# A change to a kernel

A Trainium2 kernel in Tile for eight cores. Each change is traced through the code before it is run; then its result is given, and at the end why.

## The inputs

From the reference program:

~~~python
kernel_name = 'mk_perceiver_d1_seqx_r2_7d2ef6'
~~~

The reference program's inputs, by name, type and shape, before any split over the cores:

~~~text
x: bfloat16 [8, 64, 512]
ctx_768: bfloat16 [8, 1601, 384]
L0_xattn_Wq: bfloat16 [512, 512]
L0_xattn_bq: bfloat16 [512]
L0_xattn_Wk: bfloat16 [512, 384]
L0_xattn_bk: bfloat16 [512]
L0_xattn_Wv: bfloat16 [512, 384]
L0_xattn_bv: bfloat16 [512]
L0_xattn_Wo: bfloat16 [512, 512]
L0_xattn_bo: bfloat16 [512]
L0_attn_Wq: bfloat16 [512, 512]
L0_attn_bq: bfloat16 [512]
L0_attn_Wk: bfloat16 [512, 512]
L0_attn_bk: bfloat16 [512]
L0_attn_Wv: bfloat16 [512, 512]
L0_attn_bv: bfloat16 [512]
L0_attn_Wo: bfloat16 [512, 512]
L0_attn_bo: bfloat16 [512]
L0_ffn_Wg: bfloat16 [8, 512]
L0_ffn_We: bfloat16 [8, 512, 512]
L0_ffn_be: bfloat16 [8, 512]
~~~

## The kernel

This version passes the check below.

~~~python
import concourse.bass as bass
import concourse.tile as tile
from concourse import mybir
from concourse.masks import make_identity
BF = mybir.dt.bfloat16
F32 = mybir.dt.float32
I32 = mybir.dt.int32
A = mybir.AluOpType
AF = mybir.ActivationFunctionType
PE = mybir.EngineType.PE
AX = mybir.AxisListType
NKV, D, T = 1601, 512, 64
SCALE = 1.0 / float(32.0 ** 0.5)
NT = 13
REM = NKV - 128 * (NT - 1)
CH = [0, 256, 768, 1280, 1536, NKV]
CORES = ("core_a", "core_b", "hbm")
def input_shard_spec():
    return {"x": (CORES, None, None), "ctx_768": (CORES, None, None)}
def msz(jt):
    return 128 if jt < NT - 1 else REM
def kernel(tc, ins, outs):
    nc = tc.nc
    out = outs[0]
    x, ctx = ins["x"], ins["ctx_768"]
    mm = nc.tensor.matmul
    def acc(o, l, r, start=False, stop=False, **kw):
        mm(o, l, r, start=start, stop=stop, skip_group_check=True, **kw)
    with (
        tc.sbuf_pool(name="const", bufs=1) as cp,
        tc.sbuf_pool(name="small", bufs=1) as sp,
        tc.sbuf_pool(name="pt", bufs=7) as ptp,
        tc.psum_pool(name="psO", bufs=1) as psO,
        tc.psum_pool(name="psK", bufs=2) as psK,
    ):
        nc.scalar.preload_act_table_set("natural_log_exp_and_others")
        warm = cp.tile([128, 512], BF, name="warm")
        nc.vector.memset(warm[:], 0.0)
        ident = cp.tile([128, 128], BF, name="ident")
        make_identity(nc, ident[:])
        xP = cp.tile([128, 256], BF, name="xP")
        for h in range(2):
            nc.gpsimd.dma_start(out=xP[64 * h:64 * h + 64, :], in_=x[0, :, 256 * h:256 * h + 256])
        rows = cp.tile([1, 512], BF, name="rows")
        bvr = cp.tile([128, 512], BF, name="bvr")
        nc.gpsimd.dma_start(out=rows[0:1, :], in_=ins["L0_xattn_bk"][:].unsqueeze(0))
        bqr = cp.tile([128, 256], BF, name="bqr")
        nc.vector.memset(bqr[:], 0.0)
        wkT = cp.tile([128, 3, 512], BF, name="wkT")
        wvT = cp.tile([128, 3, 512], BF, name="wvT")
        wqT = cp.tile([128, 4, 512], BF, name="wqT")
        ctxT = cp.tile([128, 3, 1616], BF, name="ctxT")
        wkn = cp.tile([128, 4, 384], BF, name="wkn")
        for q in range(2):
            nc.sync.dma_start(out=wkn[:, 2 * q:2 * q + 2, :],
                              in_=ins["L0_xattn_Wk"][256 * q:256 * q + 256, :].rearrange("(m p) c -> p m c", p=128))
        def ctx_load(c):
            hi = CH[c + 1] if c < 3 else 1600
            nc.sync.dma_start_transpose(out=ctxT[:, :, CH[c]:hi], in_=ctx[0, CH[c]:hi, :])
        ctx_load(0)
        ctx_load(1)
        nc.sync.dma_start_transpose(out=wqT[:], in_=ins["L0_xattn_Wq"][:, :])
        nc.sync.dma_start_transpose(out=wvT[:], in_=ins["L0_xattn_Wv"][:, :])
        ctx_load(2)
        ctx_load(3)
        w = {}
        for k in ["L0_xattn_Wo", "L0_attn_Wk", "L0_attn_Wv", "L0_attn_Wq", "L0_attn_Wo"]:
            w[k] = cp.tile([128, 4, 512], BF, name=k)
            nc.sync.dma_start_transpose(out=w[k][:], in_=ins[k][:, :])
        weT = []
        for e in range(8):
            t = cp.tile([128, 4, 512], BF, name=f"weT{e}")
            nc.sync.dma_start_transpose(out=t[:], in_=ins["L0_ffn_We"][e, :, :])
            weT.append(t)
        sel = cp.tile([128, 2, 64], BF, name="sel")
        nc.gpsimd.tensor_tensor(sel[:], ident[:, 0:2].unsqueeze(2).broadcast_to([128, 2, 64]),
                                ident[:, 2:3].unsqueeze(2).broadcast_to([128, 2, 64]), op=A.add)
        ones = cp.tile([128, 128], BF, name="ones")
        nc.vector.memset(ones[:], 1.0)
        eps = cp.tile([128, 1], F32, name="eps")
        nc.vector.memset(eps[:], 1e-5)
        mone = cp.tile([128, 1], F32, name="mone")
        nc.vector.memset(mone[:], -1.0)
        ez = cp.tile([128, 1], F32, name="ez")
        nc.vector.memset(ez[:], 1e-6)
        prow = cp.tile([128, 4, 256], BF, name="prow")
        nc.vector.memset(prow[:], 0.0)
        nc.vector.memset(prow[0:3, 1, :], 1.0)
        rowq = cp.tile([2, 512], BF, name="rowq")
        nc.vector.memset(rowq[:], 1.0)
        be = cp.tile([128, 512], BF, name="be")
        nc.gpsimd.memset(be[:], 0.0)
        cwT = cp.tile([128, 64], BF, name="cwT")
        cws = cp.tile([128, 128], BF, name="cws")
        nc.gpsimd.memset(cws[:], 0.0)
        wg = cp.tile([8, 512], BF, name="wg")
        nc.gpsimd.dma_start(out=bqr[0:2, :], in_=ins["L0_xattn_bq"][:].rearrange("(h c) -> h c", h=2))
        nc.gpsimd.dma_start(out=bvr[:], in_=ins["L0_xattn_bv"][:].partition_broadcast(128))
        with nc.allow_non_contiguous_dma("one row of ctx"):
            for k in range(3):
                nc.gpsimd.dma_start(
                    out=ctxT[:, k, 1600:1601],
                    in_=ctx[0, 1600:1601, 128 * k:128 * k + 128].rearrange("o p -> p o"),
                )
        V = cp.tile([128, NT, 512], BF, name="V")
        for i, k in enumerate(["L0_xattn_bo", "L0_attn_bk", "L0_attn_bv", "L0_attn_bo"]):
            nc.gpsimd.dma_start(out=prow[0:2, i, :], in_=ins[k][:].rearrange("(h c) -> h c", h=2))
        nc.gpsimd.dma_start(out=rowq[0:1, :], in_=ins["L0_attn_bq"][:].unsqueeze(0))
        nc.gpsimd.dma_start(out=be[0:8, :], in_=ins["L0_ffn_be"][:, :])
        nc.gpsimd.dma_start(out=wg[:], in_=ins["L0_ffn_Wg"][:, :])
        nc.gpsimd.memset(cwT[64:128, :], 0.0)
        vo = cp.tile([128, 8, 2, 32], BF, name="vo")
        nc.gpsimd.memset(vo[:, :, 1, :], 1.0)
        KT = cp.tile([128, 4, NKV], BF, name="KT")
        qT = cp.tile([128, 4, 64], BF, name="qT")
        bT = cp.tile([128, 4], F32, name="bT")
        wgT = cp.tile([128, 4, 8], BF, name="wgT")
        fin = cp.tile([128, 256], BF, name="fin")
        flag = cp.tile([1, 1], I32, name="flag")
        def filler(dst, n, cols=128):
            for _ in range(n):
                acc(dst, warm[:, 0:128], warm[:, 0:cols], start=True, stop=True)
        def stats(src):
            st = sp.tile([128, 2, 6], F32, name="st")
            nc.vector.bn_stats(st[:, 0, :], src)
            nc.vector.tensor_copy(st[0:64, 1, :], st[64:128, 0, :])
            nc.vector.tensor_copy(st[64:128, 1, :], st[0:64, 0, :])
            mv = sp.tile([128, 2], F32, name="mv")
            nc.vector.bn_aggr(mv[:], st[:])
            rs = sp.tile([128, 1], F32, name="rs")
            lv = sp.tile([128, 1], F32, name="lv")
            nc.scalar.activation(lv[:], mv[:, 1:2], AF.Ln, bias=eps[:], scale=1.0)
            nc.scalar.activation(rs[:], lv[:], AF.Exp, scale=-0.5)
            return mv, rs, lv
        def turn(tp, xn):
            for c in range(2):
                nc.tensor.transpose(tp[:, c, :, :], xn[:, 128 * c:128 * c + 128], ident[:])
        def ktiles(xT):
            return [xT[:, kt % 2, kt // 2, :] for kt in range(4)]
        def centred(src, mv, name):
            xc = sp.tile([128, src.shape[-1]], BF, name=name)
            nc.vector.tensor_scalar(xc[:], src, mv[:, 0:1], None, op0=A.subtract)
            return xc
        def diagonal(rs):
            dg = sp.tile([128, 128], BF, name="dg")
            nc.vector.tensor_scalar_mul(dg[:], ident[:], rs[:])
            return dg
        def turn_scaled(xc, dg, dst):
            for c in range(2):
                mm(dst[c][:], xc[:, 128 * c:128 * c + 128], dg[:], start=True, stop=True)
            xT = sp.tile([128, 2, 2, 64], BF, name="xT")
            nc.vector.tensor_copy(xT[:, 0].rearrange("p h s -> p (h s)"), dst[0][:])
            nc.scalar.copy(xT[:, 1].rearrange("p h s -> p (h s)"), dst[1][:])
            return xT
        turn_of = [0]
        def proj_tile(shape):
            turn_of[0] += 1
            return psO.tile(shape, F32, name="O1") if turn_of[0] % 3 == 0 else psK.tile(shape, F32, name="kp")
        def kproj(c, ms, act=False, pool=None, mid=None):
            n = CH[c + 1] - CH[c]
            shape = [128, len(ms), 512 // len(ms)]
            ps = pool.tile(shape, F32, name="kp") if pool else proj_tile(shape)
            for q, m in enumerate(ms):
                for k in range(3):
                    mm(ps[:, q, 0:n], wkT[:, k, 128 * m:128 * m + 128], ctxT[:, k, CH[c]:CH[c] + n], start=(k == 0), stop=(k == 2))
            if mid is not None:
                mid()
            dst = KT[:, ms[0]:ms[-1] + 1, CH[c]:CH[c] + n]
            if act:
                nc.scalar.activation(dst[:, 0], ps[:, 0, 0:n], AF.Identity, bias=bT[:, ms[0]:ms[0] + 1], scale=1.0)
            elif len(ms) == 1:
                nc.vector.tensor_scalar_add(dst[:, 0], ps[:, 0, 0:n], bT[:, ms[0]:ms[0] + 1])
            else:
                nc.vector.tensor_tensor(dst, ps[:, :, 0:n], bT[:, ms[0]:ms[-1] + 1].unsqueeze(2).broadcast_to([128, len(ms), n]), op=A.add)
        def vproj(jt):
            n = msz(jt)
            ps = proj_tile([128, 512])
            for k in range(3):
                mm(ps[0:n, :], ctxT[:, k, 128 * jt:128 * jt + n], wvT[:, k, :], start=(k == 0), stop=(k == 2))
            nc.vector.tensor_tensor(V[0:n, jt, :], ps[0:n, :], bvr[0:n, :], op=A.add)
        PT = {}
        PP, PS = {}, {}
        def pair_sum(g):
            PS[g] = cp.tile([128, 4, 256], BF, name=f"ps{g}")
            nc.vector.tensor_tensor(PS[g][:], PP[g][:, 0], PP[g][:, 1], op=A.add)
        def scores(g, pool):
            jts = [jt for jt in (2 * g, 2 * g + 1) if jt < NT]
            s = pool.tile([128, 4, 2, 256], F32, name="s")
            p = ptp.tile([128, 2, 4, 256], BF, name="p")
            for half, jt in enumerate(jts):
                n = msz(jt)
                for m in range(4):
                    for b in range(4):
                        mm(s[0:n, b, half, 64 * m:64 * m + 64], KT[32 * b:32 * b + 32, m, 128 * jt:128 * jt + n],
                           qT[32 * b:32 * b + 32, m, :], start=True, stop=True, tile_position=(32 * b, 0))
                PT[jt] = p[0:n, half]
            for half, jt in enumerate(jts):
                n = msz(jt)
                step = 256 if jt < NT - 1 else 128
                for c in range(0, 256, step):
                    nc.scalar.activation(p[0:n, half, :, c:c + step], s[0:n, :, half, c:c + step], AF.Exp, scale=SCALE)
            PP[g] = p
        def pv(O, jt, b, m, p):
            acc(O[32 * b:32 * b + 32, 64 * m:64 * m + 64], V[0:msz(jt), jt, 128 * m + 32 * b:128 * m + 32 * b + 32], p,
                start=(jt == 0 and m == 0), stop=(jt == NT - 1), tile_position=(0, 32 * b))
        def den(Z, jt, b, m0, m1, p, start):
            acc(Z[32 * b:32 * b + 32, 64 * m0:64 * m1], ones[0:msz(jt), 0:32], p,
                start=start, stop=(jt == NT - 1), tile_position=(0, 32 * b))
        def residual():
            R = psK.tile([128, 256], F32, name="kp")
            acc(R[:], ident[:], xP[:], start=True)
            acc(R[:], sel[:], prow[:, 0, :])
            return R
        def recip_den(Z):
            ld = sp.tile([128, 256], F32, name="ld")
            rd = [sp.tile([128, 128], F32, name=f"rd{c}") for c in range(2)]
            nc.scalar.activation(ld[:], Z[:], AF.Ln)
            for c in range(2):
                nc.scalar.activation(rd[c][:], ld[:, 128 * c:128 * c + 128], AF.Exp, scale=-1.0)
            return ld, rd
        def normalise(O, rd):
            ob = sp.tile([128, 256], BF, name="ob")
            for c in range(2):
                sl = slice(128 * c, 128 * c + 128)
                nc.vector.tensor_tensor(ob[:, sl], O[:, sl], rd[c][:], op=A.mult)
            return ob
        def tail(R, ob, ld, sc, psY, check):
            woT = w["L0_xattn_Wo"]
            for m in range(4):
                for h in range(2):
                    acc(R[64 * h:64 * h + 64, :], ob[:, 64 * m:64 * m + 64], woT[:, m, 256 * h:256 * h + 256], stop=(m == 3))
            Kp = psO.tile([128, 256], F32, name="O0")
            Vp = psO.tile([128, 256], F32, name="O1")
            Qp = [psY.tile([128, 2, 64], F32, name="y2"), psK.tile([128, 2, 64], F32, name="kp")]
            acc(Kp[:], sel[:], prow[:, 1, :], start=True)
            acc(Vp[:], sel[:], prow[:, 2, :], start=True)
            for g in range(4):
                acc(Qp[g // 2][:, g % 2, :], rowq[0:2, 128 * g:128 * g + 128], ones[0:2, 0:64], start=(g % 2 == 0))
            filler(sc[:, 0:128], 14)
            mv, rs, lv = stats(R[:])
            xc = centred(R[:], mv, "xc")
            xT = ktiles(turn_scaled(xc, diagonal(rs), [psY.tile([128, 128], F32, name=f"y{c}") for c in range(2)]))
            acc(R[:], sel[:], prow[:, 3, :])
            wq2, wk2, wv2, wo2 = (w["L0_attn_" + k] for k in ("Wq", "Wk", "Wv", "Wo"))
            for k in (0, 2, 1, 3):
                for h in range(2):
                    acc(Kp[64 * h:64 * h + 64, :], xT[k], wk2[:, k, 256 * h:256 * h + 256], stop=(k == 3))
            for k in range(4):
                for h in range(2):
                    acc(Vp[64 * h:64 * h + 64, :], xT[k], wv2[:, k, 256 * h:256 * h + 256], stop=(k == 3))
            for g in range(4):
                for k in range(4):
                    acc(Qp[g // 2][:, g % 2, :], wq2[:, k, 128 * g:128 * g + 128], xT[k], stop=(k == 3))
            ek = sp.tile([128, 256], F32, name="ek")
            eq = sp.tile([128, 256], F32, name="eq")
            okm = sp.tile([128, 1], F32, name="okm")
            okb = sp.tile([128, 1], BF, name="okb")
            if check:
                nc.vector.tensor_reduce(okm[:], ld[:], axis=AX.X, op=A.max, apply_absolute_value=True)
                nc.vector.tensor_scalar(okb[:], okm[:], 46.0, None, op0=A.is_le)
            phk = sp.tile([128, 256], BF, name="phk")
            phq = sp.tile([128, 256], BF, name="phq")
            nc.scalar.activation(ek[:], Kp[:], AF.Exp, bias=mone[:], scale=1.0)
            nc.scalar.copy(vo[:, :, 0, :], Vp[:].rearrange("p (g e) -> p g e", e=32))
            nc.vector.scalar_tensor_tensor(phk[:], ek[:], 1.0, Kp[:], op0=A.min, op1=A.max)
            for c in range(2):
                sl = slice(128 * c, 128 * c + 128)
                nc.scalar.activation(eq[:, sl], Qp[c][:].rearrange("p g s -> p (g s)"), AF.Exp, bias=mone[:], scale=1.0)
            kv = [psY.tile([128, 2, 64], F32, name=f"y{h}") for h in range(2)]
            for g in range(2):
                for b in range(4):
                    for h in range(2):
                        mm(kv[h][32 * b:32 * b + 32, g, :], phk[64 * h:64 * h + 64, 128 * g + 32 * b:128 * g + 32 * b + 32],
                           vo[64 * h:64 * h + 64, 4 * g + b, :, :], start=True, stop=True, tile_position=(64 * h, 32 * b))
            kvs = [sp.tile([128, 2, 64], BF, name=f"kvs{h}") for h in range(2)]
            for c in range(2):
                nc.scalar.copy(kvs[c][:], kv[c][:])
            for c in range(2):
                sl = slice(128 * c, 128 * c + 128)
                nc.vector.scalar_tensor_tensor(phq[:, sl], eq[:, sl], 1.0, Qp[c][:].rearrange("p g s -> p (g s)"), op0=A.min, op1=A.max)
            filler(sc[:, 0:128], 8)
            dnp = [psO.tile([128, 2, 64], F32, name="O0"), psY.tile([128, 2, 64], F32, name="y0")]
            nmp = psO.tile([128, 256], F32, name="O1")
            for n in (1, 0):
                for g in range(4):
                    dst = dnp[g // 2][:, g % 2, :] if n else nmp[:, 64 * g:64 * g + 64]
                    for b in range(4):
                        sl = slice(32 * b, 32 * b + 32)
                        mm(dst[sl], kvs[g // 2][sl, g % 2, 32 * n:32 * n + 32],
                           phq[sl, 64 * g:64 * g + 64], start=True, stop=True, tile_position=(32 * b, 32 * b))
            if check:
                okp = psY.tile([1, 1], F32, name="y1")
                mm(okp[:], ones[:, 0:1], okb[:], start=True, stop=True)
            dn = sp.tile([128, 256], F32, name="dn")
            o2 = sp.tile([128, 256], BF, name="o2")
            half = [slice(128 * c, 128 * c + 128) for c in range(2)]
            for c in range(2):
                nc.scalar.activation(dn[:, half[c]], dnp[c][:].rearrange("p g s -> p (g s)"), AF.Ln, bias=ez[:], scale=1.0)
            for c in range(2):
                nc.scalar.activation(dn[:, half[c]], dn[:, half[c]], AF.Exp, scale=-1.0)
                nc.vector.tensor_tensor(o2[:, half[c]], nmp[:, half[c]], dn[:, half[c]], op=A.mult)
            if check:
                nc.vector.tensor_copy(flag[:], okp[:])
            filler(sc[:, 0:128], 12)
            for k in range(4):
                for h in range(2):
                    acc(R[64 * h:64 * h + 64, :], o2[:, 64 * k:64 * k + 64], wo2[:, k, 256 * h:256 * h + 256], stop=(k == 3))
            Y = {}
            for es, tag in (((0, 1), "y0"), ((2, 3), "y1")):
                yt = psY.tile([128, 2, 256], F32, name=tag)
                for q, e in enumerate(es):
                    Y[e] = yt[:, q, :]
            sc2 = psO.tile([128, 512], F32, name="O0")
            good = nc.values_load(flag[0:1, 0:1], min_val=0, max_val=128) if check else None
            filler(sc2[:, 0:128], 13)
            mv, rs, lv = stats(R[:])
            xh = [centred(R[:, half[c]], mv, f"xh{c}") for c in range(2)]
            xl = sp.tile([128, 256], BF, name="xl")
            for c in range(2):
                nc.vector.scalar_tensor_tensor(xl[:, half[c]], R[:, half[c]], mv[:, 0:1], xh[c][:], op0=A.subtract, op1=A.subtract)
            hp = [psY.tile([128, 2, 64], BF, name=f"y{2 + c}") for c in range(2)]
            hT = sp.tile([128, 2, 2, 64], BF, name="hT")
            lp = psO.tile([128, 2, 2, 64], BF, name="O1")
            lT = sp.tile([128, 2, 2, 64], BF, name="lT")
            for c in range(2):
                nc.tensor.transpose(hp[c][:], xh[c][:], ident[:])
                nc.scalar.copy(hT[:, c], hp[c][:])
            sd = sp.tile([128, 1], F32, name="sd")
            nc.scalar.activation(sd[:], lv[:], AF.Exp, scale=0.5)
            x2 = sp.tile([128, 256], F32, name="x2")
            nc.scalar.copy(x2[:], R[:])
            xT = ktiles(hT)
            G = psO.tile([128, 8], F32, name="O0")
            def gate(part):
                l = ktiles((hT, lT)[part])
                for k in range(4):
                    for h in range(2):
                        acc(G[64 * h:64 * h + 64, :], l[k], wgT[:, k, :], start=(part == 0 and k == 0), stop=(part == 1 and k == 3))
            def expert(e, dst, l, start, ks=(0, 2, 1, 3)):
                for k in ks:
                    for h in range(2):
                        acc(dst[64 * h:64 * h + 64, :], l[k], weT[e][:, k, 256 * h:256 * h + 256], start=(start and k == 0), stop=(k == 3))
            expert(0, Y[0], xT, True, (0, 2))
            turn(lp, xl)
            nc.vector.tensor_copy(lT[:], lp[:])
            expert(0, Y[0], xT, True, (1, 3))
            gate(0)
            gate(1)
            mx = sp.tile([128, 8], F32, name="mx")
            nc.vector.max(mx[:], G[:])
            gap = sp.tile([128, 1], F32, name="gap")
            nc.vector.tensor_tensor(gap[:], mx[:, 1:2], mx[:, 0:1], op=A.subtract)
            ge = [sp.tile([128, 8], F32, name=f"ge{q}") for q in range(2)]
            for q in range(2):
                nc.vector.tensor_scalar(ge[q][:], G[:], mx[:, q:q + 1], None, op0=A.is_ge)
            w2 = sp.tile([128, 1], F32, name="w2")
            nc.scalar.activation(w2[:], gap[:], AF.Exp, scale=rs[:])
            cw = sp.tile([128, 8], F32, name="cw")
            cwu = sp.tile([128, 8], BF, name="cwu")
            cwf = sp.tile([128, 8], F32, name="cwf")
            d2 = sp.tile([128, 1], F32, name="d2")
            nc.vector.scalar_tensor_tensor(cwu[:], ge[0][:], w2[:], ge[1][:], op0=A.max, op1=A.mult)
            nc.vector.scalar_tensor_tensor(cwf[:], ge[0][:], w2[:], ge[1][:], op0=A.max, op1=A.mult)
            nc.vector.tensor_scalar(d2[:], w2[:], 1.0, sd[:], op0=A.add, op1=A.mult)
            nc.vector.reciprocal(d2[:], d2[:])
            nc.scalar.activation(cw[:], cwf[:], AF.Copy, scale=d2[:])
            for e in range(1, 3):
                expert(e, Y[e], xT, True)
            bcw = [psY.tile([128, 64], F32, name="y2"), psY.tile([128, 3, 64], F32, name="y3")]
            for q in range(4):
                mm(bcw[q > 0][:, q - 1, :] if q else bcw[0][:], cwu[:, 4 + q:5 + q].broadcast_to([128, 128]), ident[:, 0:64], start=True, stop=True)
            bcs = sp.tile([128, 3, 64], BF, name="bcs")
            xs = {}
            def weigh(e, row):
                xs[e] = sp.tile([128, 4, 64], BF, name=f"xs{e}")
                nc.vector.tensor_tensor(xs[e][:], hT[:].rearrange("p c h s -> p (c h) s"),
                                        row.unsqueeze(1).broadcast_to([128, 4, 64]), op=A.mult)
            tm = {}
            for e in (1, 3):
                tm[e] = sp.tile([128, 256], F32, name=f"tm{e}")
            expert(3, Y[3], xT, True)
            S = [psK.tile([128, 128], F32, name="kp") for c in range(2)]
            weigh(4, bcw[0][:])
            nc.scalar.copy(bcs[:], bcw[1][:])
            nc.scalar.activation(cws[:, 0:8], cwu[:], AF.Copy, scale=sd[:])
            ct = psO.tile([64, 64], F32, name="O1")
            ya = sp.tile([128, 256], F32, name="ya")
            nc.vector.scalar_tensor_tensor(ya[:], Y[0], cw[:, 0:1], x2[:], op0=A.mult, op1=A.add)
            for e in (3, 1):
                nc.scalar.activation(tm[e][:], Y[e], AF.Copy, scale=cw[:, e:e + 1])
            weigh(5, bcs[:, 0, :])
            weigh(6, bcs[:, 1, :])
            weigh(7, bcs[:, 2, :])
            nc.vector.scalar_tensor_tensor(ya[:], Y[2], cw[:, 2:3], ya[:], op0=A.mult, op1=A.add)
            nc.gpsimd.tensor_tensor(tm[1][:], tm[1][:], tm[3][:], op=A.add)
            def weighed(e, c, ks=range(4)):
                for k in ks:
                    for h in range(2):
                        acc(S[c][64 * h:64 * h + 64, :], xs[e][:, 2 * (k % 2) + k // 2, :],
                            weT[e][:, k, 256 * h + 128 * c:256 * h + 128 * c + 128], start=(e == 4 and k == 0), stop=(e == 7 and k == 3))
            for e in range(4, 7):
                for k in range(4):
                    for c in range(2):
                        weighed(e, c, [k])
                if e == 4:
                    mm(ct[:], cws[:, 0:64], ident[:, 0:64], start=True, stop=True)
                    nc.scalar.copy(cwT[0:64, :], ct[:])
                if e == 6:
                    for c in range(2):
                        for h in range(2):
                            acc(S[c][64 * h:64 * h + 64, :], cwT[:], be[:, 256 * h + 128 * c:256 * h + 128 * c + 128])
            for c in range(2):
                weighed(7, c)
            for c in range(2):
                sl = slice(128 * c, 128 * c + 128)
                nc.vector.tensor_tensor(ya[:, sl], ya[:, sl], tm[1][:, sl], op=A.add)
            for c in range(2):
                sl = slice(128 * c, 128 * c + 128)
                nc.vector.scalar_tensor_tensor(fin[:, sl], S[c][:], d2[:], ya[:, sl], op0=A.mult, op1=A.add)
            return good
        def exact(O, Z, psY):
            for t in range(2):
                for b in range(4):
                    mx4 = sp.tile([128, 4], F32, name="mx4")
                    nmx = sp.tile([128, 1], F32, name="nmx")
                    pn = sp.tile([128, 1616], BF, name="pn")
                    pt2 = sp.tile([128, NT, 128], BF, name="pt2")
                    ch = []
                    for c in range(4):
                        n = min(512, NKV - 512 * c)
                        st = psY.tile([128, 512], F32, name=f"y{c}")
                        for a in range(2):
                            mm(st[64 * a:64 * a + 64, 0:n], qT[32 * b:32 * b + 32, 2 * t + a, :],
                               KT[32 * b:32 * b + 32, 2 * t + a, 512 * c:512 * c + n], start=True, stop=True, tile_position=(32 * b, 64 * a))
                        nc.vector.tensor_reduce(mx4[:, c:c + 1], st[:, 0:n], axis=AX.X, op=A.max)
                        ch.append((st, n))
                    nc.vector.tensor_reduce(nmx[:], mx4[:], axis=AX.X, op=A.max)
                    nc.vector.tensor_scalar_mul(nmx[:], nmx[:], -SCALE)
                    for c, (st, n) in enumerate(ch):
                        nc.scalar.activation(pn[:, 512 * c:512 * c + n], st[:, 0:n], AF.Exp, bias=nmx[:], scale=SCALE)
                    for g in range(0, NT, 4):
                        ptp2 = psK.tile([128, 4, 128], BF, name="kp")
                        for jt in range(g, min(g + 4, NT)):
                            nc.tensor.transpose(ptp2[0:msz(jt), jt - g, :], pn[:, 128 * jt:128 * jt + msz(jt)], ident[:])
                        for jt in range(g, min(g + 4, NT)):
                            nc.vector.tensor_copy(pt2[0:msz(jt), jt, :], ptp2[0:msz(jt), jt - g, :])
                    for jt in range(NT):
                        p = pt2[0:msz(jt), jt, :]
                        den(Z, jt, b, 2 * t, 2 * t + 2, p, jt == 0 and t == 0)
                        for a in range(2):
                            m = 2 * t + a
                            pv(O, jt, b, m, p[:, 64 * a:64 * a + 64])
        with tc.manual_schedule(engines={PE, mybir.EngineType.DVE, mybir.EngineType.Activation}):
            with tc.psum_pool(name="psA", bufs=4) as psA:
                scr = psO.tile([128, 512], F32, name="O0")
                filler(scr[:], 5, 512)
                def key_bias():
                    bps = psO.tile([128, 4], F32, name="O1")
                    for m in range(4):
                        mm(bps[:, m:m + 1], rows[0:1, 128 * m:128 * m + 128], ones[0:1, 0:1], start=True, stop=True)
                    nc.vector.tensor_copy(bT[:], bps[:])
                for m in range(4):
                    wp = psA.tile([128, 3, 128], BF, name="kp")
                    for k in range(3):
                        nc.tensor.transpose(wp[:, k, :], wkn[:, m, 128 * k:128 * k + 128], ident[:])
                    (nc.vector.tensor_copy, nc.scalar.copy)[m % 2](wkT[:, :, 128 * m:128 * m + 128], wp[:])
                kproj(0, [0], False, psA, key_bias)
                kproj(0, [1], True, psA)
                mv, rs, lv = stats(xP[:])
                kproj(0, [2], False, psA)
                kproj(0, [3], True, psA)
                xn = sp.tile([128, 256], BF, name="xn")
                nc.vector.tensor_scalar(xn[:], xP[:], mv[:, 0:1], rs[:], op0=A.subtract, op1=A.mult)
                kproj(1, [0], False, psA)
                kproj(1, [1], True, psA)
                xT = sp.tile([128, 2, 2, 64], BF, name="xT")
                def turn_query():
                    tp = psO.tile([128, 2, 2, 64], BF, name="O1")
                    turn(tp, xn)
                    nc.vector.tensor_copy(xT[:], tp[:])
                kproj(1, [2], False, psA, turn_query)
                xT = ktiles(xT)
                kproj(1, [3], True, psA)
            with tc.psum_pool(name="psS", bufs=1) as psS:
                qp = psO.tile([128, 256], F32, name="O0")
                acc(qp[:], sel[:], bqr[:], start=True)
                for kt in range(4):
                    for h in range(2):
                        acc(qp[64 * h:64 * h + 64, :], xT[kt], wqT[:, kt, 256 * h:256 * h + 256], stop=(kt == 3))
                qs = sp.tile([128, 256], BF, name="qs")
                nc.scalar.copy(qs[:], qp[:])
                vproj(0)
                qtp = psO.tile([128, 2, 2, 64], BF, name="O0")
                for c in range(2):
                    nc.tensor.transpose(qtp[:, c, :, :], qs[:, 128 * c:128 * c + 128], ident[:])
                nc.scalar.copy(qT[:].rearrange("p (h c) s -> p c h s", h=2), qtp[:])
                vproj(1)
                bw = psO.tile([128, 4, 8], F32, name="O0")
                for k in range(4):
                    mm(bw[:, k, :], wg[:, 128 * k:128 * k + 128], ident[0:8, 0:8], start=True, stop=True)
                nc.vector.tensor_copy(wgT[:], bw[:])
                scores(0, psS)
                O = psO.tile([128, 256], F32, name="O0")
                def run(*steps):
                    for st in steps:
                        if st[0] == "k":
                            kproj(st[1], st[2:])
                        elif st[0] == "ka":
                            kproj(st[1], st[2:], True)
                        elif st[0] == "v":
                            vproj(st[1])
                        elif st[0] == "s":
                            scores(st[1], psS)
                        elif st[0] == "+":
                            pair_sum(st[1])
                        elif st[0] == "o":
                            for jt in st[1:]:
                                for m in range(4):
                                    for b in range(4):
                                        pv(O, jt, b, m, PT[jt][:, b, 64 * m:64 * m + 64])
                run(("v", 2), ("k", 2, 0), ("k", 2, 1), ("s", 1), ("k", 2, 2), ("ka", 2, 3), ("v", 3), ("+", 0),
                    ("s", 2), ("v", 4), ("+", 1), ("v", 5), ("o", 0, 1, 2, 3), ("s", 3), ("k", 3, 0, 1), ("k", 3, 2, 3),
                    ("k", 4, 0, 1, 2, 3), ("+", 2), ("s", 4), ("v", 6), ("v", 7), ("v", 8), ("+", 3), ("s", 5), ("v", 9), ("+", 4),
                    ("o", 4, 5, 6, 7), ("v", 10), ("s", 6), ("+", 5), ("v", 11), ("v", 12))
                Z = psO.tile([128, 256], F32, name="O1")
                for g in range(6):
                    for b in range(4):
                        den(Z, 0, b, 0, 4, PS[g][:, b, :], g == 0)
                for b in range(4):
                    den(Z, NT - 1, b, 0, 4, PT[NT - 1][:, b, :], False)
                ld, rd = recip_den(Z)
                run(("o", 8, 9, 10, 11, 12))
                R = residual()
                ob = normalise(O, rd)
            with tc.psum_pool(name="psY", bufs=1) as psY:
                sc = psY.tile([128, 512], F32, name="y3")
                good = tail(R, ob, ld, sc, psY, True)
                with tc.If(good < 128):
                    O = psO.tile([128, 256], F32, name="O0")
                    Z = psO.tile([128, 256], F32, name="O1")
                    exact(O, Z, psY)
                    R = residual()
                    ld, rd = recip_den(Z)
                    ob = normalise(O, rd)
                    sc = psY.tile([128, 512], F32, name="y3")
                    tail(R, ob, ld, sc, psY, False)
        cuts = [0, 32, 64, 96, 128]
        part = [slice(a, b) for a, b in zip(cuts, cuts[1:])]
        nq = len(part)
        every = [cp.tile([128, 8, 256], BF, name=f"every{q}") for q in range(nq)]
        with tc.collective(replica_groups=[list(range(8))], shared_outs=[every[q][part[q]] for q in range(nq)], sems=nq) as cc:
            inc = [cc.remote_dma_broadcast_einops(every[q][part[q]], fin[part[q]], remote_sem=cc.sems[q],
                                                  repeat="R p f -> S p R f") for q in range(nq)]
            for q in range(nq):
                cc.wait_inc(cc.sems[q], inc[q], acquire=[every[q][part[q]]])
        for q in range(nq):
            h, r, n = cuts[q] // 64, cuts[q] % 64, cuts[q + 1] - cuts[q]
            eng = nc.scalar if q % 2 else nc.sync
            eng.dma_start(out=out[:, r:r + n, 256 * h:256 * h + 256].rearrange("b s c -> s b c"), in_=every[q][part[q]])
~~~

## The check

Each version is built for the chip and then run in the instruction-level simulator with its race detector on. The run must end, and the outputs must be finite and agree with the reference within bounds. A version can fail by a data race, a semaphore race, a deadlock, NaN or inf, wrong values, a read of memory that it has not written, or a refusal by the build. The simulator fills memory that was never written with NaN and refuses most reads of bytes that still belong to an earlier tile. Tile gives a tile its slot at its first write; tiles of one tag take their slots in the order in which the code first writes them, while other ready work may be reordered; a deadlock over slots is found when the kernel is built.

## Change 1, to the kernel above

~~~diff
--- before.py
+++ after.py
@@ -67,6 +67,8 @@
         for k in ["L0_xattn_Wo", "L0_attn_Wk", "L0_attn_Wv", "L0_attn_Wq", "L0_attn_Wo"]:
             w[k] = cp.tile([128, 4, 512], BF, name=k)
             nc.sync.dma_start_transpose(out=w[k][:], in_=ins[k][:, :])
+        won = cp.tile([128, 4, 512], BF, name="won")
+        nc.sync.dma_start(out=won[:], in_=ins["L0_attn_Wo"][:, :].rearrange("(m p) c -> p m c", p=128))
         weT = []
         for e in range(8):
             t = cp.tile([128, 4, 512], BF, name=f"weT{e}")
@@ -224,7 +226,8 @@
                 sl = slice(128 * c, 128 * c + 128)
                 nc.vector.tensor_tensor(ob[:, sl], O[:, sl], rd[c][:], op=A.mult)
             return ob
-        def tail(R, ob, ld, sc, psY, check):
+        def tail(R, ob, ld, psY, check):
+            half = [slice(128 * c, 128 * c + 128) for c in range(2)]
             woT = w["L0_xattn_Wo"]
             for m in range(4):
                 for h in range(2):
@@ -236,11 +239,26 @@
             acc(Vp[:], sel[:], prow[:, 2, :], start=True)
             for g in range(4):
                 acc(Qp[g // 2][:, g % 2, :], rowq[0:2, 128 * g:128 * g + 128], ones[0:2, 0:64], start=(g % 2 == 0))
-            filler(sc[:, 0:128], 14)
+            wgp = psY.tile([128, 5, 8], F32, name="y3")
+            for m in range(4):
+                for k in range(4):
+                    mm(wgp[:, m, :], won[:, k, 128 * m:128 * m + 128], wgT[:, k, :], start=(k == 0), stop=(k == 3))
+            for k in range(4):
+                mm(wgp[:, 4, :], ones[:], wgT[:, k, :], start=(k == 0), stop=(k == 3))
+            yt = [psY.tile([128, 128], F32, name=f"y{c}") for c in range(2)]
+            filler(yt[0][:], 8)
             mv, rs, lv = stats(R[:])
             xc = centred(R[:], mv, "xc")
-            xT = ktiles(turn_scaled(xc, diagonal(rs), [psY.tile([128, 128], F32, name=f"y{c}") for c in range(2)]))
+            wgo = [sp.tile([128, 4, 8], BF, name=f"wgo{q}") for q in range(2)]
+            nwg = sp.tile([128, 8], F32, name="nwg")
+            nc.scalar.copy(wgo[0][:], wgp[:, 0:4, :])
+            nc.scalar.activation(nwg[:], wgp[:, 4, :], AF.Copy, scale=-1.0)
+            xT = ktiles(turn_scaled(xc, diagonal(rs), yt))
             acc(R[:], sel[:], prow[:, 3, :])
+            rh = sp.tile([128, 256], BF, name="rh")
+            rl = sp.tile([128, 256], BF, name="rl")
+            nc.scalar.copy(rh[:], R[:])
+            nc.vector.tensor_tensor(wgo[1][:], wgp[:, 0:4, :], wgo[0][:], op=A.subtract)
             wq2, wk2, wv2, wo2 = (w["L0_attn_" + k] for k in ("Wq", "Wk", "Wv", "Wo"))
             for k in (0, 2, 1, 3):
                 for h in range(2):
@@ -258,6 +276,7 @@
             if check:
                 nc.vector.tensor_reduce(okm[:], ld[:], axis=AX.X, op=A.max, apply_absolute_value=True)
                 nc.vector.tensor_scalar(okb[:], okm[:], 46.0, None, op0=A.is_le)
+            nc.vector.tensor_tensor(rl[:], R[:], rh[:], op=A.subtract)
             phk = sp.tile([128, 256], BF, name="phk")
             phq = sp.tile([128, 256], BF, name="phq")
             nc.scalar.activation(ek[:], Kp[:], AF.Exp, bias=mone[:], scale=1.0)
@@ -278,7 +297,11 @@
             for c in range(2):
                 sl = slice(128 * c, 128 * c + 128)
                 nc.vector.scalar_tensor_tensor(phq[:, sl], eq[:, sl], 1.0, Qp[c][:].rearrange("p g s -> p (g s)"), op0=A.min, op1=A.max)
-            filler(sc[:, 0:128], 8)
+            rp = psY.tile([128, 2, 2, 2, 64], BF, name="y3")
+            for q, r in enumerate((rh, rl)):
+                turn(rp[:, q], r)
+            rT = sp.tile([128, 2, 2, 2, 64], BF, name="rT")
+            nc.vector.tensor_copy(rT[:], rp[:])
             dnp = [psO.tile([128, 2, 64], F32, name="O0"), psY.tile([128, 2, 64], F32, name="y0")]
             nmp = psO.tile([128, 256], F32, name="O1")
             for n in (1, 0):
@@ -293,7 +316,6 @@
                 mm(okp[:], ones[:, 0:1], okb[:], start=True, stop=True)
             dn = sp.tile([128, 256], F32, name="dn")
             o2 = sp.tile([128, 256], BF, name="o2")
-            half = [slice(128 * c, 128 * c + 128) for c in range(2)]
             for c in range(2):
                 nc.scalar.activation(dn[:, half[c]], dnp[c][:].rearrange("p g s -> p (g s)"), AF.Ln, bias=ez[:], scale=1.0)
             for c in range(2):
@@ -301,60 +323,48 @@
                 nc.vector.tensor_tensor(o2[:, half[c]], nmp[:, half[c]], dn[:, half[c]], op=A.mult)
             if check:
                 nc.vector.tensor_copy(flag[:], okp[:])
-            filler(sc[:, 0:128], 12)
+            G = psY.tile([128, 8], F32, name="y2")
+            sc = psY.tile([128, 512], F32, name="y3")
+            def gate(l, wt, first=False, last=False):
+                for k in range(4):
+                    for h in range(2):
+                        acc(G[64 * h:64 * h + 64, :], l[k], wt[:, k, :], start=(first and k == 0), stop=(last and k == 3))
+            for q in range(2):
+                gate(ktiles(rT[:, q]), wgT, first=(q == 0))
+            filler(sc[:, 0:128], 9)
             for k in range(4):
                 for h in range(2):
                     acc(R[64 * h:64 * h + 64, :], o2[:, 64 * k:64 * k + 64], wo2[:, k, 256 * h:256 * h + 256], stop=(k == 3))
-            Y = {}
-            for es, tag in (((0, 1), "y0"), ((2, 3), "y1")):
-                yt = psY.tile([128, 2, 256], F32, name=tag)
-                for q, e in enumerate(es):
-                    Y[e] = yt[:, q, :]
-            sc2 = psO.tile([128, 512], F32, name="O0")
+            for q in range(2):
+                gate([o2[:, 64 * k:64 * k + 64] for k in range(4)], wgo[q], last=(q == 1))
+            y01 = psY.tile([128, 2, 256], F32, name="y0")
+            y2 = psY.tile([128, 256], F32, name="y1")
+            Y = [y01[:, 0, :], y01[:, 1, :], y2[:]]
             good = nc.values_load(flag[0:1, 0:1], min_val=0, max_val=128) if check else None
-            filler(sc2[:, 0:128], 13)
+            filler(sc[:, 0:128], 11)
             mv, rs, lv = stats(R[:])
             xh = [centred(R[:, half[c]], mv, f"xh{c}") for c in range(2)]
-            xl = sp.tile([128, 256], BF, name="xl")
-            for c in range(2):
-                nc.vector.scalar_tensor_tensor(xl[:, half[c]], R[:, half[c]], mv[:, 0:1], xh[c][:], op0=A.subtract, op1=A.subtract)
-            hp = [psY.tile([128, 2, 64], BF, name=f"y{2 + c}") for c in range(2)]
+            hp = [psO.tile([128, 2, 64], BF, name=f"O{c}") for c in range(2)]
             hT = sp.tile([128, 2, 2, 64], BF, name="hT")
-            lp = psO.tile([128, 2, 2, 64], BF, name="O1")
-            lT = sp.tile([128, 2, 2, 64], BF, name="lT")
             for c in range(2):
                 nc.tensor.transpose(hp[c][:], xh[c][:], ident[:])
                 nc.scalar.copy(hT[:, c], hp[c][:])
+            xT = ktiles(hT)
             sd = sp.tile([128, 1], F32, name="sd")
             nc.scalar.activation(sd[:], lv[:], AF.Exp, scale=0.5)
-            x2 = sp.tile([128, 256], F32, name="x2")
-            nc.scalar.copy(x2[:], R[:])
-            xT = ktiles(hT)
-            G = psO.tile([128, 8], F32, name="O0")
-            def gate(part):
-                l = ktiles((hT, lT)[part])
-                for k in range(4):
-                    for h in range(2):
-                        acc(G[64 * h:64 * h + 64, :], l[k], wgT[:, k, :], start=(part == 0 and k == 0), stop=(part == 1 and k == 3))
-            def expert(e, dst, l, start, ks=(0, 2, 1, 3)):
-                for k in ks:
-                    for h in range(2):
-                        acc(dst[64 * h:64 * h + 64, :], l[k], weT[e][:, k, 256 * h:256 * h + 256], start=(start and k == 0), stop=(k == 3))
-            expert(0, Y[0], xT, True, (0, 2))
-            turn(lp, xl)
-            nc.vector.tensor_copy(lT[:], lp[:])
-            expert(0, Y[0], xT, True, (1, 3))
-            gate(0)
-            gate(1)
+            lg = sp.tile([128, 8], F32, name="lg")
+            nc.vector.scalar_tensor_tensor(lg[:], nwg[:], mv[:, 0:1], G[:], op0=A.mult, op1=A.add)
             mx = sp.tile([128, 8], F32, name="mx")
-            nc.vector.max(mx[:], G[:])
+            nc.vector.max(mx[:], lg[:])
             gap = sp.tile([128, 1], F32, name="gap")
             nc.vector.tensor_tensor(gap[:], mx[:, 1:2], mx[:, 0:1], op=A.subtract)
             ge = [sp.tile([128, 8], F32, name=f"ge{q}") for q in range(2)]
             for q in range(2):
-                nc.vector.tensor_scalar(ge[q][:], G[:], mx[:, q:q + 1], None, op0=A.is_ge)
+                nc.vector.tensor_scalar(ge[q][:], lg[:], mx[:, q:q + 1], None, op0=A.is_ge)
             w2 = sp.tile([128, 1], F32, name="w2")
             nc.scalar.activation(w2[:], gap[:], AF.Exp, scale=rs[:])
+            x2 = sp.tile([128, 256], F32, name="x2")
+            nc.scalar.copy(x2[:], R[:])
             cw = sp.tile([128, 8], F32, name="cw")
             cwu = sp.tile([128, 8], BF, name="cwu")
             cwf = sp.tile([128, 8], F32, name="cwf")
@@ -363,46 +373,41 @@
             nc.vector.scalar_tensor_tensor(cwf[:], ge[0][:], w2[:], ge[1][:], op0=A.max, op1=A.mult)
             nc.vector.tensor_scalar(d2[:], w2[:], 1.0, sd[:], op0=A.add, op1=A.mult)
             nc.vector.reciprocal(d2[:], d2[:])
+            def expert(e):
+                for k in (0, 2, 1, 3):
+                    for h in range(2):
+                        acc(Y[e][64 * h:64 * h + 64, :], xT[k], weT[e][:, k, 256 * h:256 * h + 256], start=(k == 0), stop=(k == 3))
+            expert(0)
+            expert(1)
+            bcw = psY.tile([128, 5, 64], F32, name="y3")
+            for q in range(5):
+                for j in range(2):
+                    mm(bcw[64 * j:64 * j + 64, q, :], cwu[:, 3 + q:4 + q].broadcast_to([128, 64]), ident[:, 0:64], start=True, stop=True)
+            expert(2)
+            bcs = sp.tile([128, 5, 64], BF, name="bcs")
+            nc.scalar.copy(bcs[:], bcw[:])
             nc.scalar.activation(cw[:], cwf[:], AF.Copy, scale=d2[:])
-            for e in range(1, 3):
-                expert(e, Y[e], xT, True)
-            bcw = [psY.tile([128, 64], F32, name="y2"), psY.tile([128, 3, 64], F32, name="y3")]
-            for q in range(4):
-                mm(bcw[q > 0][:, q - 1, :] if q else bcw[0][:], cwu[:, 4 + q:5 + q].broadcast_to([128, 128]), ident[:, 0:64], start=True, stop=True)
-            bcs = sp.tile([128, 3, 64], BF, name="bcs")
+            nc.scalar.activation(cws[:, 0:8], cwu[:], AF.Copy, scale=sd[:])
+            ct = psO.tile([64, 64], F32, name="O0")
             xs = {}
-            def weigh(e, row):
+            for e in range(3, 8):
                 xs[e] = sp.tile([128, 4, 64], BF, name=f"xs{e}")
                 nc.vector.tensor_tensor(xs[e][:], hT[:].rearrange("p c h s -> p (c h) s"),
-                                        row.unsqueeze(1).broadcast_to([128, 4, 64]), op=A.mult)
-            tm = {}
-            for e in (1, 3):
-                tm[e] = sp.tile([128, 256], F32, name=f"tm{e}")
-            expert(3, Y[3], xT, True)
+                                        bcs[:, e - 3, :].unsqueeze(1).broadcast_to([128, 4, 64]), op=A.mult)
+            ya = sp.tile([128, 256], F32, name="ya")
+            for e in range(3):
+                nc.vector.scalar_tensor_tensor(ya[:], Y[e], cw[:, e:e + 1], ya[:] if e else x2[:], op0=A.mult, op1=A.add)
             S = [psK.tile([128, 128], F32, name="kp") for c in range(2)]
-            weigh(4, bcw[0][:])
-            nc.scalar.copy(bcs[:], bcw[1][:])
-            nc.scalar.activation(cws[:, 0:8], cwu[:], AF.Copy, scale=sd[:])
-            ct = psO.tile([64, 64], F32, name="O1")
-            ya = sp.tile([128, 256], F32, name="ya")
-            nc.vector.scalar_tensor_tensor(ya[:], Y[0], cw[:, 0:1], x2[:], op0=A.mult, op1=A.add)
-            for e in (3, 1):
-                nc.scalar.activation(tm[e][:], Y[e], AF.Copy, scale=cw[:, e:e + 1])
-            weigh(5, bcs[:, 0, :])
-            weigh(6, bcs[:, 1, :])
-            weigh(7, bcs[:, 2, :])
-            nc.vector.scalar_tensor_tensor(ya[:], Y[2], cw[:, 2:3], ya[:], op0=A.mult, op1=A.add)
-            nc.gpsimd.tensor_tensor(tm[1][:], tm[1][:], tm[3][:], op=A.add)
             def weighed(e, c, ks=range(4)):
                 for k in ks:
                     for h in range(2):
                         acc(S[c][64 * h:64 * h + 64, :], xs[e][:, 2 * (k % 2) + k // 2, :],
-                            weT[e][:, k, 256 * h + 128 * c:256 * h + 128 * c + 128], start=(e == 4 and k == 0), stop=(e == 7 and k == 3))
-            for e in range(4, 7):
+                            weT[e][:, k, 256 * h + 128 * c:256 * h + 128 * c + 128], start=(e == 3 and k == 0), stop=(e == 7 and k == 3))
+            for e in range(3, 7):
                 for k in range(4):
                     for c in range(2):
                         weighed(e, c, [k])
-                if e == 4:
+                if e == 3:
                     mm(ct[:], cws[:, 0:64], ident[:, 0:64], start=True, stop=True)
                     nc.scalar.copy(cwT[0:64, :], ct[:])
                 if e == 6:
@@ -412,11 +417,7 @@
             for c in range(2):
                 weighed(7, c)
             for c in range(2):
-                sl = slice(128 * c, 128 * c + 128)
-                nc.vector.tensor_tensor(ya[:, sl], ya[:, sl], tm[1][:, sl], op=A.add)
-            for c in range(2):
-                sl = slice(128 * c, 128 * c + 128)
-                nc.vector.scalar_tensor_tensor(fin[:, sl], S[c][:], d2[:], ya[:, sl], op0=A.mult, op1=A.add)
+                nc.vector.scalar_tensor_tensor(fin[:, half[c]], S[c][:], d2[:], ya[:, half[c]], op0=A.mult, op1=A.add)
             return good
         def exact(O, Z, psY):
             for t in range(2):
@@ -533,8 +534,7 @@
                 R = residual()
                 ob = normalise(O, rd)
             with tc.psum_pool(name="psY", bufs=1) as psY:
-                sc = psY.tile([128, 512], F32, name="y3")
-                good = tail(R, ob, ld, sc, psY, True)
+                good = tail(R, ob, ld, psY, True)
                 with tc.If(good < 128):
                     O = psO.tile([128, 256], F32, name="O0")
                     Z = psO.tile([128, 256], F32, name="O1")
@@ -542,8 +542,7 @@
                     R = residual()
                     ld, rd = recip_den(Z)
                     ob = normalise(O, rd)
-                    sc = psY.tile([128, 512], F32, name="y3")
-                    tail(R, ob, ld, sc, psY, False)
+                    tail(R, ob, ld, psY, False)
         cuts = [0, 32, 64, 96, 128]
         part = [slice(a, b) for a, b in zip(cuts, cuts[1:])]
         nq = len(part)
~~~

### Trace

1. Hunks in order.
 - New constant `won` [128,4,512] BF, loaded by a sync DMA among the transposes.
 - `tail` loses `sc` and defines `half` at its top.
 - `wgp` (tag y3) takes Wo·Wg products and a column sum. `yt` (y0, y1) is made early and `yt[0]` receives filler. `wgo`, `nwg`, `rh`, `rl` are new.
 - `rp` (y3) and `rT` hold the transposes of `rh` and `rl`.
 - `G` moves to y2 and is summed in two halves around the R update; `sc` is y3.
 - `Y` becomes `y01` (tag y0) and `y2` (tag y1). `hp` moves to O0/O1. `lg` replaces G. `xl`, `lT` and `lp` go.
 - `bcw` becomes [128,5,64] on y3. Expert 3 joins the weighed set; `tm` and the gpsimd add go; `ct` moves to O0.
 - Both callers drop `sc`.

2. Is the `won` load legal and correctly indexed? The same tensor is already read by `dma_start_transpose`, so its elements are 2-byte and no cast occurs on the sync queue. Its layout is won[p,m,c] = Wo[128m+p, c]. The Trainium skill's DMA page says a transpose next to ordinary DMAs needs nothing extra.

3. Algebra of `wgp`: `mm(wgp[:, m, :], won[:, k, 128*m:128*m+128], wgT[:, k, :])` gives, at partition p', the sum over k and p of Wo[128k+p, 128m+p']·Wg[e, 128k+p]. That is the gate weight for input feature j = 128m+p'. The use is `gate([o2[:, 64*k:64*k+64] ...], wgo[q])`, and `o2[:, 64*k...]` is feature block k, as in the R update with `wo2[:, k, ...]`. The indices agree. Row 4 uses `ones[:]` as stationary, so every partition gets the sum of Wg over all 512 features; `nwg` negates it.

4. Do the five groups in one bank destroy each other? A start clears written-bits of the whole 2 KiB bank in the quadrants written, but not data. Groups run one after another: m=0 with k=0..3, up to m=3, then row 4. Each is finished before the next start, so no later matmul needs the cleared bits. The size is 5·8·4 = 160 bytes.

5. Is R complete, apart from the attention output, when `rh` reads it? `acc(R[:], sel[:], prow[:, 3, :])` precedes `nc.scalar.copy(rh[:], R[:])`, so the output bias is in. `rl` is written by DVE before the PE's o2 update, and Tile holds that update behind R's readers. Both `rh` and `rl` therefore see one value. The PSUM page allows a synchronised read of a partial sum, and R's later matmuls use no start, so the accumulation survives.

6. Logits: G = (rh+rl)·Wg + o2·(wgo0+wgo1), and R at the end is that same prefix plus o2·Wo. Then `lg` = nwg·mean + G = (R − mean)·Wg. The old G had the same meaning, and `rs` is still applied in `w2`. The high and low bf16 parts keep about 16 bits on each side, comparable with the old xh plus xl pair, so the expert choice should hold.
 Do partitions match? G rows 64h+s take all four k for each h, so both halves hold token s's logits, and `mv` is combined across halves by `stats`.

7. `rT` indexing: `turn(rp[:, q], r)` writes [128,2,64] per c, and `ktiles(rT[:, q])` picks [:, kt%2, kt//2, :], the same convention as `xT`. The destination is 2·2·2·64·2 = 1024 bytes, in one bank. The runs are even and contiguous, so a bf16 transpose lands in place. The DVE copy of `rp` has four free dims, all contiguous; the SBUF page names a 4-D layout, so the operand fits.

8. G's flags: `start=(first and k == 0)` fires at q=0, k=0 for h=0 (quadrants 0,1) and h=1 (quadrants 2,3). All later calls, including the last two after the R update, have no start. Filler in `sc` is on y3 and R is on a psK bank, so nothing clears G's bits in between.

9. Slot order per tag, one slot each except `kp`, which has two.
 - y3: wgp, rp, sc, bcw. `rp` waits for `wgo[0]`, `nwg`, `wgo[1]`; all of these precede it on ACT and DVE. `sc` waits for the `rT` copy, and `bcw` for filler.
 - y2: Qp[0], G. Qp[0]'s last reader is `phq`, issued before.
 - y0: yt[0], kv[0], dnp[1], y01. y1: yt[1], kv[1], okp, y2. `okp` is read by the `flag` copy, which stands before.
 - O0: Kp, dnp[0], hp[0], ct; O1: Vp, nmp, hp[1]. The readers `dn`, `o2` and `hT` all precede the next write.
 - kp: R and Qp[1], then both S tiles. R's last reader, `x2`, is emitted before `weighed`, so S[1] gets its slot.

10. Can the manual order on PE, ACT and DVE make a cycle? PE reaches `rp` needing `rl`. DVE emits `rl` after `wgo[1]`, which needs ACT's `wgo[0]`, which needs only PE's early `wgp`. ACT's `rh` needs PE's bias matmul, which sits behind the `turn_scaled` matmuls, whose inputs precede. DVE's `rT` needs PE's transposes, which need nothing later from DVE. For the late part, `lg` needs G, finished before `hp`; `cwu` follows; PE's `bcw` needs `cwu`; ACT's `bcs` needs `bcw`; DVE's `xs` needs `bcs`. Every arrow points backward in code order.

11. `bcw`: the stationary is `cwu[:, 3+q:4+q].broadcast_to([128, 64])`, q up to 4 reaching column 7, and output rows 64j get cwu[s, 3+q]. Its size is 1280 bytes. `bcs[:, e-3, :]` for e=3 is index 0 and for e=7 is index 4. S starts at `e == 3 and k == 0` and stops at e=7. Direct experts are 0..2 with `cw`; the `be` product still covers all eight rows and is added once at e=6. Nothing is lost or doubled.

12. Expert banks: `expert(1)` starts in the bank of finished `Y[0]`, clearing bits only; `Y[0]` data stays. DVE reads of Y[0] and PE writes of Y[1] share a bank, and Tile serialises them.

13. Operands: `rl`, `wgo[1]`, `lg` and `ya` each have one PSUM input. `xs` reads two SBUF inputs, both starting at partition 0. No gpsimd PSUM access is added.

14. Space: `won` adds 4096 bytes. In `small`, about 3 KB of new tiles meets about 3 KB removed (`xl`, `lT`, `tm`). Constants come to about 148,000 bytes, `pt` 28,672 and `small` about 26,000: near 202,500 against about 212,800. About 10 KB remains.

15. In the If body the second `tail` rewrites the same tags. `won` and `wgT` are constants written before; `check` False skips only `okm`, `okp` and `flag`. Nothing is read unwritten.

16. Weighing: no fault was found. The riskiest access is G split around the R update, with `rh`/`rl` taken from a live accumulator. It is closed by the bias matmul standing before `nc.scalar.copy(rh[:], R[:])` and by G's single start. The remaining doubt is gate precision and an unseen builder rule. The forecast is a pass.

Verdict before the run: it passes the check (chance of passing: 87 in 100).

### Result

The version passed the check.

## Why change 1 passed

A near version read memory that it had not written, or went out of bounds:

~~~text
concourse.bass_interp.WorkerFailure: Worker process crashed during simulation: 1 (exit code 1), 2 (exit code 1), 3 (exit code 1), 4 (exit code 1), 5 (exit code 1), 6 (exit code 1), 7 (exit code 1), 8 (exit code 1)
Worker 1 raised RuntimeError: Attempt to read data for psum tensor y1_1199 (id: 66) accessed memory that's potentially conflicting with
- s_677 (line 190, id: 41)
- s_789 (line 190, id: 44)
- y1_1071 (line 288, 
~~~

From that version to this one:

~~~diff
--- before.py
+++ after.py
@@ -384,4 +384,5 @@
                 for j in range(2):
                     mm(bcw[64 * j:64 * j + 64, q, :], cwu[:, 3 + q:4 + q].broadcast_to([128, 64]), ident[:, 0:64], start=True, stop=True)
+            expert(2)
             bcs = sp.tile([128, 5, 64], BF, name="bcs")
             nc.scalar.copy(bcs[:], bcw[:])
@@ -397,5 +398,4 @@
             for e in range(3):
                 nc.vector.scalar_tensor_tensor(ya[:], Y[e], cw[:, e:e + 1], ya[:] if e else x2[:], op0=A.mult, op1=A.add)
-            expert(2)
             S = [psK.tile([128, 128], F32, name="kp") for c in range(2)]
             def weighed(e, c, ks=range(4)):
~~~

The likeliest break was moving Y[2] to its own tile. `y2 = psY.tile([128, 256], F32, name="y1")` has exactly one writer, `expert(2)`, and one reader, the `e == 2` trip of `nc.vector.scalar_tensor_tensor(ya[:], Y[e], cw[:, e:e + 1], ...)`.

This version emits `expert(2)` after the `bcw` matmuls and before that loop, so the read depends on the matmuls. In the near version the call stood after the loop. Its third trip then read a y1 tile that no instruction had yet written, from bytes that older tiles had used. The message fits this: it refuses a read of "psum tensor y1_1199" as potentially conflicting with `s_677`, `s_789` and `y1_1071`, where the printed list breaks off. The message does not print the reading instruction, but the code leaves only `y2`: line 288 makes `kv`, so `y1_1071` is `kv[1]`; after it that call of `tail` makes only `okp` and `y2` on tag y1, `okp` is written before its read in both versions, and the moved `expert(2)` writes only `y2`. The rule is the check's: a tile gets its slot at its first write, and most reads of bytes still belonging to an earlier tile are refused, this one among them. Tile orders conflicting accesses as the code emits them, so it cannot pull a later write of a tile ahead of an earlier read of it.

The rest holds in the code: `prow[:, 3, :]` enters R before `rh` and `rl` read it. G has one start per 64-row half, in the first `gate`. Each y3 tile's readers precede the next y3 tile's first write.

The trace in hindsight. The forecast was right. Steps 5, 8 and 9 carried it: R complete before `rh`, G started once, and tag successors behind their readers. One detail is wrong: step 15 says that `check` False skips only `okm`, `okp` and `flag`, but the write of `okb` and `nc.values_load` are skipped too, which changes nothing here. The trace was incomplete at the place the near run exposes: step 11 says "Direct experts are 0..2 with `cw`" and step 15 says "Nothing is read unwritten", but no step set `expert(2)` against the `ya` loop. The conclusion was true and the check was missing. The pass settles both doubts of step 16 for this check: gate precision on its inputs, and an unseen builder rule. A chip run: not run.

To carry over. When a change gives an accumulator its own tile or moves the matmuls that fill it, find the one call that writes it and check that it is emitted before the first read.
